# A change to a kernel

A Trainium2 kernel in raw Bass. Each change is traced through the code before it is run; then its result is given, and at the end why.

## The inputs

The reference program's inputs, by name, type and shape:

~~~text
x: float32 [3125, 256]
src: int32 [50000]
dst: int32 [50000]
L0_gnn_W1: float32 [3, 256, 256]
L0_gnn_b1: float32 [3, 256]
L0_gnn_W2: float32 [3, 256, 256]
L0_gnn_b2: float32 [3, 256]
L0_gnn_eps: float32 [3]
L0_gnn_gamma: float32 [3, 256]
L0_gnn_beta: float32 [3, 256]
L0_mix_w_qkv: float32 [256, 768]
L0_mix_b_qkv: float32 [768]
L0_mix_norm_g: float32 [256]
L0_mix_norm_b: float32 [256]
L0_mix_w_fc1: float32 [256, 768]
L0_mix_b_fc1: float32 [768]
L0_mix_w_fc2: float32 [768, 256]
L0_mix_b_fc2: float32 [256]
L0_ffn_router_w: float32 [8, 256]
L0_ffn_w1: float32 [8, 256, 256]
L0_ffn_b1: float32 [8, 256]
L0_ffn_w2: float32 [8, 256, 256]
L0_ffn_b2: float32 [8, 256]
~~~

## The kernel

This version passes the check below. Parts that the changes do not touch are left out, as marked.

~~~python
import concourse.bass as bass
from concourse import mybir
from contextlib import ExitStack
def pipelined(eng, steps, count, unroll=2, head=2):
    lag = max(l for l, _ in steps)
    start = -(-(lag + head) // unroll) * unroll
    end = count // unroll * unroll
    def peeled(i):
        for l, fn in steps:
            if 0 <= i - l < count:
                fn(i - l, (i - l) % unroll, (i - l) // unroll)
    if end - start < 2 * unroll:
        for i in range(count + lag):
            peeled(i)
        return
    for i in range(start):
        peeled(i)
    with eng.Fori(start // unroll, end // unroll) as turn:
        for u in range(unroll):
            for l, fn in steps:
                slot = (u - l) % unroll
                back = (u - l - slot) // unroll
                fn(turn * unroll + (u - l), slot, turn + back)
    for i in range(end, count + lag):
        peeled(i)
def graph_block_kernel(nc, x, src, dst, gW1, gb1, gW2, gb2, geps, ggamma, gbeta,
# ... lines 27 to 33 left out
    AX = mybir.AxisListType
    N, D = x.shape
    E = src.shape[0]
    L = gW1.shape[0]
    X = router_w.shape[0]
    F = w_fc1.shape[1]
    P = 125
    NT = N // P
    KD = D // 128
    KF = F // 128
    HD = 64
    ET = E // P
# ... lines 46 to 48 left out
    KW = 17
    WIN = 128 * KW
# ... lines 51 to 54 left out
    with ctx:
# ... lines 56 to 58 left out
        def sem(name):
            return ctx.enter_context(nc.semaphore(name))
        def sems(name, n=2):
            return [ctx.enter_context(nc.semaphore(f"{name}{i}")) for i in range(n)]
        ident = sb("ident", [128, 128])
        zT = sb("zT", [128, KD, N])
# ... lines 65 to 67 left out
        st = sb("st", [P, 2, 6])
        mv = sb("mv", [P, 2, 2])
        ve = sb("ve", [P, 2])
        rs = sb("rs", [P, 2])
        b1c = sb("b1c", [128, KD])
        sorted_ok = sb("sorted_ok", [1, 1])
        fast = sb("fast", [1, 1], i32)
        arena = sb("arena", [128, NT * NT * P // 2 + 1])
        work = sb("work", [128, 4864])
        def carve(area, at=0):
            where = [at]
            def take(parts, *shape, dt=fp32):
                n = 1
                for d in shape:
                    n *= d
                words = n if dt in (fp32, i32) else (n + 1) // 2
                v = area[0:parts, where[0]:where[0] + words]
                where[0] += words
                assert where[0] <= area.shape[1], (where, area.shape)
                if dt != fp32:
                    v = v.bitcast(dt)[:, 0:n]
                if len(shape) == 2:
                    v = v.rearrange("p (a b) -> p a b", a=shape[0])
                if len(shape) == 3:
                    v = v.rearrange("p (a b c) -> p a b c", a=shape[0], b=shape[1])
                return v
            return take
        table = arena[0:P, 0:NT * NT * P // 2 + 1].bitcast(fp16)[:, 0:NT * NT * P].rearrange(
            "p (j i d) -> p j i d", j=NT, i=NT)
        take = carve(work)
        tin = take(P, 2, D)
        xn = take(P, 2, D + 1)
        pre = take(P, 2, D)
        base = take(P, 2, D)
        res = take(P, 2, D)
        tTs = take(128, 2, KD, P)
        W1 = take(128, KD, D)
        W2 = take(128, KD, D)
        b2bc = take(P, D)
        gabc = take(P, D)
# ... lines 108 to 114 stand in the diff
        bqkv = take(1, 3 * D)
        bqcol = take(128, KD)
# ... lines 117 to 122 left out
        bf2 = take(P, D)
# ... lines 124 to 132 left out
        wqT = take(128, KD, D)
# ... lines 134 to 139 stand in the diff
        dst_next = take(P, 1, dt=i32)
        dst_nextf = take(P, 1)
        ones_col = take(P, ET)
        cmp_ = take(P, ET)
        cnt = take(P, NT)
        lo = take(1, NT + 1)
        span = take(1, NT)
        sflag = take(1, 4)
        start_f = take(1, NT)
        start_i = take(1, NT, dt=i32)
        wsrc = take(128, NT * KW, dt=i32)
        wdst = take(128, NT * KW, dt=i32)
# ... lines 152 to 157 left out
        take = carve(work)
# ... lines 159 to 175 left out
        take = carve(arena, (NT - 1) * NT * P // 2)
# ... lines 177 to 180 left out
        take = carve(arena)
# ... lines 182 to 188 left out
        take = carve(arena)
        tin3 = take(P, 2, D)
        gTe = take(128, 2, KD, P)
        tT = take(128, KD, N)
        acc = take(P, NT, D)
# ... lines 194 to 206 left out
        eb1 = take(128, X, KD)
# ... lines 208 to 214 stand in the diff
        s_hi, s_lo = sem("s_hi"), sem("s_lo")
        w_ld, w_pool, w_dve, w_pe, w_win = sem("w_ld"), sem("w_pool"), sem("w_dve"), sem("w_pe"), sem("w_win")
        b_oh, b_s2, b_s4, b_ov, b_rank, b_x = sem("b_oh"), sem("b_s2"), sem("b_s4"), sem("b_ov"), sem("b_rank"), sem("b_x")
        b_rk, b_or, b_v, b_vs, b_g, b_tab, b_ev = (sem("b_rk"), sem("b_or"), sem("b_v"), sem("b_vs"), sem("b_g"),
                                                   sem("b_tab"), sem("b_ev"))
        w_step, w_tri = sem("w_step"), sem("w_tri")
# ... lines 221 to 228 stand in the diff
        a_tab, a_iota, a_idx, a_oh, a_mm, a_add = (sem("a_tab"), sem("a_iota"), sem("a_idx"), sem("a_oh"),
                                                   sem("a_mm"), sem("a_add"))
        a_dst = sem("a_dst")
        a_row = sems("a_row")
        l_w, l_open = sem("l_w"), sem("l_open")
        l_ld = sems("l_ld"); l_st = sems("l_st")
        l_m1, l_re, l_m2, l_hb, l_pre = sem("l_m1"), sem("l_re"), sem("l_m2"), sem("l_hb"), sem("l_pre")
        l_bn, l_mv, l_ve, l_rs, l_nrm = sem("l_bn"), sem("l_mv"), sem("l_ve"), sem("l_rs"), sem("l_nrm")
        l_ga, l_be, l_h, l_hT, l_zT = sem("l_ga"), sem("l_be"), sem("l_h"), sem("l_hT"), sem("l_zT")
        e_w = sem("e_w")
        t_ld = sems("t_ld"); t_ld2 = sems("t_ld2")
        t_x2, t_bn, t_mv, t_ve, t_rs, t_t = (sem("t_x2"), sem("t_bn"), sem("t_mv"), sem("t_ve"), sem("t_rs"), sem("t_t"))
        t_acc, t_T, t_Ts, t_cp, t_lg, t_lgs = (sem("t_acc"), sem("t_T"), sem("t_Ts"), sem("t_cp"), sem("t_lg"), sem("t_lgs"))
        r_d, r_a, r_p = sem("r_d"), sem("r_a"), sem("r_p")
        c_sl, c_T, c_Ts, c_b, c_acc = sem("c_sl"), sem("c_T"), sem("c_Ts"), sem("c_b"), sem("c_acc")
        x_m1, x_g, x_m2, x_acc, x_out = sem("x_m1"), sem("x_g"), sem("x_m2"), sem("x_acc"), sem("x_out")
        past = {e.engine: sem(f"past_{n}") for n, e in (('sp', nc.sync), ('pe', nc.tensor), ('dve', nc.vector),
                                                        ('act', nc.scalar), ('pool', nc.gpsimd))}
# ... lines 247 to 252 stand in the diff
            return t[:, bass.ds(j, 1), :].rearrange("p a k -> p k a").broadcast_to([128, KW, NT])
# ... lines 254 to 263 stand in the diff
            sp.dma_start(bqcol[:, :], b_qkv[0:D].rearrange("(k p) -> p k", p=128)).then_inc(s_wld, 16)
# ... lines 265 to 269 left out
            sp.dma_start(bf2[:, :], b_fc2.rearrange("(a n) -> a n", a=1).broadcast_to([P, D])).then_inc(s_wld, 16)
# ... lines 271 to 302 stand in the diff
            sp.wait_ge(b_flag, 1)
            with sp.Fori(0, L) as l:
                sp.sem_inc(l_open, 1)
                sp.dma_start(W1[:, :, :], gW1[bass.ds(l, 1), :, :].rearrange("a (k p) n -> p (a k) n", p=128)).then_inc(l_w, 16)
                sp.dma_start(W2[:, :, :], gW2[bass.ds(l, 1), :, :].rearrange("a (k p) n -> p (a k) n", p=128)).then_inc(l_w, 16)
                sp.dma_start(b1c[:, :], gb1[bass.ds(l, 1), :].rearrange("a (k p) -> p (a k)", p=128)).then_inc(l_w, 16)
                sp.dma_start(b2bc[:, :], gb2[bass.ds(l, 1), :].broadcast_to([P, D])).then_inc(l_w, 16)
                sp.dma_start(gabc[:, :], ggamma[bass.ds(l, 1), :].broadcast_to([P, D])).then_inc(l_w, 16)
                sp.dma_start(bebc[:, :], gbeta[bass.ds(l, 1), :].broadcast_to([P, D])).then_inc(l_w, 16)
                def load_h(t, s, turn):
                    if not (isinstance(t, int) and t < 2):
                        sp.wait_ge(l_hb, l * NT + t - 1)
                    sp.dma_start(tin[:, s, :], h_dram[rows_of(t), :]).then_inc(l_ld[s], 16)
                def store_h(t, s, turn):
                    sp.wait_ge(l_h, l * NT + t + 1)
                    sp.dma_start(h_dram[rows_of(t), :], res[:, s, :]).then_inc(l_st[s], 16)
# ... lines 319 to 337 left out
            def load_t(t, s, turn):
                if not (isinstance(t, int) and t < 2):
                    sp.wait_ge(t_x2, t - 1)
                sp.dma_start(tin[:, s, :], h_dram[rows_of(t), :]).then_inc(t_ld[s], 16)
                sp.dma_start(tin3[:, s, :], acc_dram[rows_of(t), :]).then_inc(t_ld2[s], 16)
            pipelined(sp, [(0, load_t)], NT)
            def store_out(t, s, turn):
                sp.wait_ge(x_acc, X * (t + 1))
                sp.dma_start(out[rows_of(t), :], acc[:, bass.ds(t, 1), :].rearrange("p a d -> p (a d)")).then_inc(x_out, 16)
            pipelined(sp, [(0, store_out)], NT)
            sp.wait_ge(x_out, 16 * NT)
        @block.tensor
# ... lines 350 to 357 stand in the diff
                return isinstance(t, int) and t == NT - 1
            def norm_x(t, s, turn):
                pe.wait_ge(s_xn, t + 1)
                if not (isinstance(t, int) and t < 2):
                    pe.wait_ge(s_zT, t - 1)
                for k in range(KD):
                    i = nc.tensor.transpose(bank[s][:, k * P:(k + 1) * P], xn[:, s, k * 128:(k + 1) * 128], ident[0:P, 0:P])
                i.then_inc(s_xT, 1)
                for k in range(KD):
# ... lines 367 to 373 stand in the diff
            for k in range(KD):
                i = mm(bank[4][0:1, k * 128:(k + 1) * 128], lhsT=Gs[:, k, D:D + 1], rhs=ident[:, :], start=True, stop=True)
# ... lines 376 to 407 left out
            for m in range(KD):
                for a in range(KD):
                    mm(bank[m][:, a * 128:(a + 1) * 128], lhsT=wqT[:, a, m * 128:(m + 1) * 128], rhs=attnT[:, a, :],
                       start=True, stop=True)
            for a in range(KD):
                i = mm(bank[4][0:1, a * 128:(a + 1) * 128], lhsT=bqcol[:, a:a + 1], rhs=attnT[:, a, :], start=True, stop=True)
            i.then_inc(f_pe, 1)
# ... lines 415 to 427 stand in the diff
                    pe.wait_ge(m_pre, t)
                for k in range(KD):
                    i = mm(bank[2][0:P, 0:D], lhsT=tTs[:, s, k, :], rhs=Mw[:, k, :], start=(k == 0), stop=(k == KD - 1))
                i.then_inc(m_xf, 1)
            def mix_hT(t, s, turn):
                pe.wait_ge(m_hm, t + 1)
# ... lines 434 to 438 left out
            def mix_f1(t, s, turn):
# ... lines 440 to 442 left out
                for m in range(KF):
                    o = bank[4 + 2 * s + m // 4][:, m % 4 * P:(m % 4 + 1) * P]
                    for k in range(KD):
                        i = mm(o, lhsT=fc1[:, k, m * 128:(m + 1) * 128], rhs=hmT[:, s, k, :], start=(k == 0), stop=(k == KD - 1))
                i.then_inc(m_f1, 1)
            def mix_f2(t, s, turn):
                pe.wait_ge(m_g, t + 1)
                if not (isinstance(t, int) and t == 0):
                    pe.wait_ge(m_out, t)
# ... lines 452 to 458 stand in the diff
                if not (isinstance(j, int) and j < 2):
                    pe.wait_ge(b_x, j - 1)
                mm(bank[s][:, 0:KW * NT], lhsT=tri[:, :], rhs=OH[:, s, NT:], start=True, stop=False)
                for k in range(1, KW, 4):
                    i = mm(bank[s][:, k * NT:KW * NT], lhsT=ones16[:, :], rhs=S4[:, s, 0:(KW - k) * NT],
# ... lines 464 to 489 left out
            with pe.Fori(0, L) as l:
# ... lines 491 to 547 left out
                def h_T(t, s, turn):
                    pe.wait_ge(l_h, l * NT + t + 1)
                    if not (isinstance(t, int) and t < 2):
                        pe.wait_ge(l_zT, l * NT + t - 1)
                    for k in range(KD):
                        i = nc.tensor.transpose(bank[4 + s][:, k * P:(k + 1) * P], res[:, s, k * 128:(k + 1) * 128], ident[0:P, 0:P])
                    i.then_inc(l_hT, 1)
                pipelined(pe, [(7, h_T), (2, mlp2), (0, mlp1)], NT)
                pe.wait_ge(l_zT, (l + 1) * NT)
            pe.wait_ge(e_w, 16 * 9)
# ... lines 558 to 564 stand in the diff
            def tok_lg(t, s, turn):
                pe.wait_ge(t_Ts, t + 1)
                if not (isinstance(t, int) and t < 2):
                    pe.wait_ge(t_lgs, t - 1)
# ... lines 569 to 575 stand in the diff
                    pe.wait_ge(c_Ts, t - 1)
                nc.tensor.transpose(bank[4 + s][0:X, 0:P], cslot[:, s, :], ident[0:P, 0:P]).then_inc(c_T, 1)
            def cmb_b(t, s, turn):
                pe.wait_ge(c_Ts, t + 1)
# ... lines 580 to 586 stand in the diff
                s = e % 2
# ... lines 588 to 602 left out
            pipelined(pe, [(2, exp2), (0, exp1)], NT * X, unroll=X)
        @block.vector
        def _(dve):
            v = nc.vector
            v.memset(xn[:, :, D:D + 1], 1.0).then_inc(s_const, 1)
# ... lines 608 to 644 stand in the diff
            def norm(t, s, turn):
                dve.wait_ge(s_rs, t + 1)
                if not (isinstance(t, int) and t < 2):
# ... lines 648 to 659 stand in the diff
            i.then_inc(f_dve, 1)
# ... lines 661 to 680 left out
            v.tensor_scalar(amax[:, :], amax[:, :], -float(HD) ** -0.5, None, ALU.mult).then_inc(f_dve, 1)
# ... lines 682 to 691 left out
                v.tensor_copy(Mw[:, m, :], bank[m][:, 0:D])
# ... lines 693 to 703 stand in the diff
                dve.wait_ge(m_bn, t + 1)
                alone(dve)
                v.bn_aggr(mv[:, s, :], st[:, s, :]).then_inc(m_mv, 1)
            def mix_norm(t, s, turn):
                dve.wait_ge(m_rs, t + 1)
                if not (isinstance(t, int) and t < 2):
                    dve.wait_ge(m_hT, t - 1)
# ... lines 711 to 719 stand in the diff
            step(v.tensor_copy(wdf[:, :], wdst[:, :]))
            step(v.tensor_tensor(wdf[:, :], wdf[:, :], wbase[:, :], ALU.subtract))
            step(v.tensor_scalar(wt1[:, :], wdf[:, :], 0.0, None, ALU.is_ge))
            step(v.scalar_tensor_tensor(valid[:, :], wdf[:, :], float(P), wt1[:, :], ALU.is_lt, ALU.mult))
            step(v.tensor_scalar(wt1[:, :], wsf[:, :], 1.0 / P, -(0.5 - 0.5 / P), ALU.mult, ALU.add))
# ... lines 725 to 727 left out
            dve.wait_ge(m_out, NT)
            dve.wait_ge(m_st[0], 16 * (NT - NT // 2))
            dve.wait_ge(m_st[1], 16 * (NT // 2))
# ... lines 731 to 789 left out
            with dve.Fori(0, L) as l:
# ... lines 791 to 826 left out
                def pre_ln(t, s, turn):
# ... lines 828 to 831 left out
                    v.tensor_tensor(pre[:, s, :], bank[2 + s][0:P, 0:D], base[:, s, :], ALU.add).then_inc(l_pre, 1)
                def stats_ln(t, s, turn):
                    dve.wait_ge(l_pre, l * NT + t + 1)
                    v.bn_stats(st[:, s, :], pre[:, s, :]).then_inc(l_bn, 1)
                    dve.wait_ge(l_bn, l * NT + t + 1)
                    alone(dve)
                    v.bn_aggr(mv[:, s, :], st[:, s, :]).then_inc(l_mv, 1)
                def ln(t, s, turn):
# ... lines 840 to 842 left out
                    v.scalar_tensor_tensor(xn[:, s, 0:D], pre[:, s, :], mv[:, s, 0:1], gabc[:, :], ALU.subtract,
                                           ALU.mult).then_inc(l_nrm, 1)
                    dve.wait_ge(l_nrm, l * NT + t + 1)
                    v.scalar_tensor_tensor(xn[:, s, 0:D], xn[:, s, 0:D], rs[:, s:s + 1], bebc[:, :], ALU.mult,
                                           ALU.add).then_inc(l_be, 1)
# ... lines 848 to 856 stand in the diff
            def tok_n(t, s, turn):
                dve.wait_ge(t_rs, t + 1)
# ... lines 859 to 869 stand in the diff
                i.then_inc(r_d, 1)
# ... lines 871 to 898 left out
            v.tensor_tensor(comb[:, :, :], pr[:, :, :], wide(0), ALU.mult).then_inc(r_p, 1)
            def cmb_cp(t, s, turn):
                dve.wait_ge(c_T, t + 1)
# ... lines 902 to 914 stand in the diff
                s = e % 2
# ... lines 916 to 918 left out
                v.scalar_tensor_tensor(acc_of(n), bank[2 + s][0:P, 0:D],
                                       comb[:, bass.ds(n, 1), e:e + 1].rearrange("p a x -> p (a x)"),
                                       acc_of(n), ALU.mult, ALU.add).then_inc(x_acc, 1)
            pipelined(dve, [(0, exp_acc)], NT * X, unroll=X)
        @block.scalar
        def _(act):
            a = nc.scalar
            act.wait_ge(s_const, 5)
            def z0(t, s, turn):
                act.wait_ge(s_xT, t + 1)
                alone(act)
                a.activation(zT[:, :, rows_of(t)], bank[s][:, 0:KD * P].rearrange("p (k n) -> p k n", k=KD), ACT.Copy).then_inc(s_zT, 1)
            def high(t, s, turn):
# ... lines 932 to 938 stand in the diff
                    r = slice(hh * HD, (hh + 1) * HD)
                    i = a.activation(attn[r, b, r], bank[7][r, b * 128 + hh * HD:b * 128 + (hh + 1) * HD], ACT.Exp,
# ... lines 941 to 950 stand in the diff
                    act.wait_ge(m_f1, t - 1)
                a.activation(hmT[:, s, :, :], bank[1][:, 0:KD * P].rearrange("p (k n) -> p k n", k=KD), ACT.Copy).then_inc(m_hTs, 1)
            def mix_gelu(t, s, turn):
# ... lines 954 to 956 left out
                for m in range(KF):
# ... lines 958 to 964 stand in the diff
                    w = min(4, NT - 4 * g)
                    act.wait_ge(b_tab, j * NG + g + 1)
                    alone(act)
                    a.activation(table[:, bass.ds(j, 1), 4 * g:4 * g + w, :].rearrange("p a i d -> p (a i d)"),
                                 bank[4 + q][0:P, 0:w * P], ACT.Copy).then_inc(b_ev, 1)
            pipelined(act, [(0, evict)], NT)
            with act.Fori(0, L) as l:
# ... lines 972 to 979 left out
                def relu2(t, s, turn):
# ... lines 981 to 985 left out
                    a.activation(res[:, s, :], xn[:, s, 0:D], ACT.Relu).then_inc(l_h, 1)
                    act.wait_ge(l_h, l * NT + t + 1)
                    alone(act)
                    a.activation(part_of(t, 0), res[:, s, :], ACT.Copy).then_inc(l_hi, 1)
                def z_next(t, s, turn):
                    act.wait_ge(l_hT, l * NT + t + 1)
                    alone(act)
                    a.activation(zT[:, :, rows_of(t)], bank[4 + s][:, 0:KD * P].rearrange("p (k n) -> p k n", k=KD), ACT.Copy).then_inc(l_zT, 1)
                pipelined(act, [(8, z_next), (6, relu2), (1, relu1)], NT)
            def tok_Ts(t, s, turn):
# ... lines 996 to 1004 stand in the diff
            def exp_g(t, e, n):
# ... lines 1006 to 1014 left out
        def _(pool):
            g = nc.gpsimd
            g.memset(eps1[:, L:L + 1], 0.0).then_inc(s_eps, 1)
            g.memset(half[:, :], -0.5).then_inc(s_const, 1)
            g.memset(ones_row[:, :], 1.0)
            g.memset(ident[:, :], 0.0).then_inc(a_idx, 1)
# ... lines 1021 to 1024 left out
            def rsqrt(s, begin, mid, mid_n, end):
                alone(pool)
                g.tensor_scalar(ve[:, s:s + 1], mv[:, s, 1:2], EPS, None, ALU.add).then_inc(mid, 1)
                pool.wait_ge(mid, mid_n)
                g.tensor_tensor(rs[:, s:s + 1], ve[:, s:s + 1], half[0:P, :], ALU.pow).then_inc(end, 1)
            def norm_rs(t, s, turn):
                pool.wait_ge(s_mv, t + 1)
                rsqrt(s, s_mv, s_ve, t + 1, s_rs)
# ... lines 1033 to 1039 stand in the diff
                pool.wait_ge(m_ld[s], 16 * (turn + 1))
                if not (isinstance(t, int) and t < 2):
                    pool.wait_ge(m_pre, t - 1)
                g.tensor_tensor(base[:, s, :], tin[:, s, :], cbc[:, :], ALU.add).then_inc(m_xb, 1)
            def mix_rs(t, s, turn):
# ... lines 1045 to 1057 stand in the diff
            g.iota(iota1[:, :], pattern=[[1, 128]], base=1, channel_multiplier=0, allow_small_or_imprecise_dtypes=True)
            g.memset(OH[:, :, 0:NT], 0.0)
# ... lines 1060 to 1062 left out
            g.affine_select(out=tri[:, :], in_=tri[:, :], compare_op=ALU.is_gt, fill=0.0, base=0,
                            pattern=[[1, 128]], channel_multiplier=-1).then_inc(w_pool, 1)
            pool.wait_ge(w_pool, 3)
# ... lines 1066 to 1082 left out
            with pool.Fori(0, L) as l:
# ... lines 1084 to 1086 left out
                with pool.Else():
# ... lines 1088 to 1095 left out
                    for f in range(KD):
# ... lines 1097 to 1105 left out
                        if f:
                            pool.wait_ge(a_mm, (l * KD + f) * ET)
                        pipelined(pool, [(0, gather)], ET)
                pool.wait_ge(l_w, 96 * (l + 1))
                def hb(t, s, turn):
# ... lines 1111 to 1113 left out
                    g.tensor_tensor(base[:, s, :], tin[:, s, :], b2bc[:, :], ALU.add).then_inc(l_hb, 1)
# ... lines 1115 to 1117 left out
                def h_low(t, s, turn):
                    pool.wait_ge(l_hi, l * NT + t + 1)
                    alone(pool)
# ... lines 1121 to 1145 stand in the diff
                    pool.wait_ge(c_T, t - 1)
                alone(pool)
                g.tensor_copy(cslot[:, s, :], comb[:, bass.ds(t, 1), :].rearrange("p a x -> p (a x)")).then_inc(c_sl, 1)
            pipelined(pool, [(0, cmb_sl)], NT)
_INS = ['x', 'src', 'dst', 'L0_gnn_W1', 'L0_gnn_b1', 'L0_gnn_W2', 'L0_gnn_b2', 'L0_gnn_eps', 'L0_gnn_gamma',
# ... lines 1151 to 1172 left out
~~~

## The check

Each version is built for the chip and then run in the instruction-level simulator with its race detector on. The run must end, and the outputs must be finite and agree with the reference within bounds. A version can fail by a data race, a semaphore race, a deadlock, NaN or inf, wrong values, a read of memory that it has not written, or a refusal by the build. The simulator fills memory that was never written with NaN and refuses most reads of bytes that still belong to an earlier tile.

## Change 1, to the kernel above

~~~diff
--- before.py
+++ after.py
@@ -108,7 +108,6 @@
         bebc = take(P, D)
         take = carve(arena)
         ones_row = take(1, 128)
-        tin2 = take(P, 2, D)
         hmT = take(128, 2, KD, P)
         gT = take(128, 2, KF, P)
         wqkv = take(128, KD, 3 * D)
@@ -134,6 +133,8 @@
         Mw = take(128, KD, D)
         crow = take(1, D)
         cbc = take(P, D)
+        take = carve(arena, 13000)
+        x_all = take(P, NT, D)
         take = carve(arena, 20000)
         dst_all = take(P, ET, dt=i32)
         dst_allf = take(P, ET)
@@ -208,7 +209,7 @@
         eb2 = take(X, D)
         bank = [ctx.enter_context(nc.psum_tensor(f"bank{i}", [128, 512], fp32)) for i in range(8)]
         s_const, s_wld, s_eps = sem("s_const"), sem("s_wld"), sem("s_eps")
-        x_ld = sems("x_ld"); xn_st = sems("xn_st")
+        x_ld = sems("x_ld", 4); xn_st = sems("xn_st")
         s_bn, s_mv, s_ve, s_rs, s_xn = sem("s_bn"), sem("s_mv"), sem("s_ve"), sem("s_rs"), sem("s_xn")
         s_xT, s_zT, s_G = sem("s_xT"), sem("s_zT"), sem("s_G")
         f_pe, f_dve, f_act = sem("f_pe"), sem("f_dve"), sem("f_act")
@@ -221,8 +222,8 @@
         b_m, b_flag = sem("b_m"), sem("b_flag")
         d_mm = sem("d_mm")
         l_hi, l_lo = sem("l_hi"), sem("l_lo")
-        m_ld = sems("m_ld"); m_ldx = sems("m_ldx"); m_st = sems("m_st")
-        m_xT, m_xTs, m_xf, m_xb, m_pre = sem("m_xT"), sem("m_xTs"), sem("m_xf"), sem("m_xb"), sem("m_pre")
+        m_ld = sems("m_ld"); m_st = sems("m_st")
+        m_xTs, m_xf, m_xb, m_pre = sem("m_xTs"), sem("m_xf"), sem("m_xb"), sem("m_pre")
         m_bn, m_mv, m_ve, m_rs, m_hm = sem("m_bn"), sem("m_mv"), sem("m_ve"), sem("m_rs"), sem("m_hm")
         m_r1, m_res, m_hT, m_hTs, m_f1 = sem("m_r1"), sem("m_res"), sem("m_hT"), sem("m_hTs"), sem("m_f1")
         m_g, m_f2, m_out = sem("m_g"), sem("m_f2"), sem("m_out")
@@ -247,6 +248,10 @@
         x_t = x.rearrange("(t p) d -> t p d", p=P)
         def part_of(t, part):
             return Hs[:, bass.ds(t, 1), part, :].rearrange("p a d -> p (a d)")
+        def row_of(area, t):
+            return area[:, bass.ds(t, 1), :].rearrange("p a d -> p (a d)")
+        def acc_of(t):
+            return row_of(acc, t)
         def rows_of(t):
             return bass.ds(t * P, P)
         def over_tiles(t, j):
@@ -254,10 +259,15 @@
         block = ctx.enter_context(nc.Block())
         def alone(eng):
             eng.sem_inc(past[eng.engine], 1)
+        T_WIN = 10
         NW = 9
         NU = KD * NC
         @block.sync
         def _(sp):
+            x_at = 0
+            for n, (w, nth) in enumerate([(1, 0), (2, 1), (3, 2), (9, 3), (10, 3)]):
+                sp.dma_start(x_all[:, x_at:x_at + w, :], x[x_at * P:(x_at + w) * P, :].rearrange("(t p) d -> p t d", p=P)).then_inc(x_ld[nth], 16)
+                x_at += w
             sp.dma_start(eps1[:, 0:L], geps.rearrange("(a l) -> a l", a=1).broadcast_to([128, L])).then_inc(s_eps, 16)
             sp.dma_start(wqkv[:, :, :], w_qkv.rearrange("(k p) n -> p k n", p=128)).then_inc(s_wld, 16)
             sp.dma_start(bqkv[:, :], b_qkv.rearrange("(a n) -> a n", a=1)).then_inc(s_wld, 16)
@@ -271,32 +281,27 @@
             sp.dma_start(dst_all[:, :], dst.rearrange("(p t) -> p t", p=P)).then_inc(w_ld, 16)
             sp.wait_ge(w_pool, 1)
             sp.dma_start(dst_next[0:P - 1, :], dst[ET:E].rearrange("(p t) -> p t", t=ET)[:, 0:1]).then_inc(w_ld, 16)
-            def load_x(t, s, turn):
-                if not (isinstance(t, int) and t < 2):
-                    sp.wait_ge(s_xn, t - 1)
-                sp.dma_start(tin[:, s, :], x[rows_of(t), :]).then_inc(x_ld[s], 16)
             def store_xn(t, s, turn):
                 sp.wait_ge(s_xn, t + 1)
                 sp.dma_start(h_dram[rows_of(t), :], xn[:, s, 0:D]).then_inc(xn_st[s], 16)
-            pipelined(sp, [(0, load_x), (2, store_xn)], NT)
-            sp.wait_ge(w_dve, 3)
-            with sp.Fori(0, NT) as j:
-                at = sp.value_load(start_i[0:1, bass.ds(j, 1)], min_val=0, max_val=E - WIN)
-                sp.dma_start(wsrc[:, bass.ds(j * KW, KW)], src[bass.ds(at, WIN)].rearrange("(p k) -> p k", p=128)).then_inc(w_win, 16)
-                sp.dma_start(wdst[:, bass.ds(j * KW, KW)], dst[bass.ds(at, WIN)].rearrange("(p k) -> p k", p=128)).then_inc(w_win, 16)
+            pipelined(sp, [(0, store_xn)], NT)
             sp.wait_ge(xn_st[0], 16 * (NT - NT // 2))
             sp.wait_ge(xn_st[1], 16 * (NT // 2))
             def load_mix(t, s, turn):
                 if not (isinstance(t, int) and t < 2):
                     sp.wait_ge(m_xb, t - 1)
-                    sp.wait_ge(m_xT, t - 1)
-                    sp.wait_ge(m_res, t - 1)
                 sp.dma_start(tin[:, s, :], h_dram[rows_of(t), :]).then_inc(m_ld[s], 16)
-                sp.dma_start(tin2[:, s, :], x[rows_of(t), :]).then_inc(m_ldx[s], 16)
             def store_mix(t, s, turn):
                 sp.wait_ge(m_out, t + 1)
-                sp.dma_start(acc_dram[rows_of(t), :], pre[:, s, :]).then_inc(m_st[s], 16)
-            pipelined(sp, [(0, load_mix), (3, store_mix)], NT)
+                sp.dma_start(acc_dram[rows_of(t), :], res[:, s, :]).then_inc(m_st[s], 16)
+            def load_windows(t, s, turn):
+                if isinstance(t, int) and t == T_WIN:
+                    sp.wait_ge(w_dve, 3)
+                    with sp.Fori(0, NT) as j:
+                        at = sp.value_load(start_i[0:1, bass.ds(j, 1)], min_val=0, max_val=E - WIN)
+                        sp.dma_start(wsrc[:, bass.ds(j * KW, KW)], src[bass.ds(at, WIN)].rearrange("(p k) -> p k", p=128)).then_inc(w_win, 16)
+                        sp.dma_start(wdst[:, bass.ds(j * KW, KW)], dst[bass.ds(at, WIN)].rearrange("(p k) -> p k", p=128)).then_inc(w_win, 16)
+            pipelined(sp, [(11, store_mix), (3, load_windows), (0, load_mix)], NT)
             sp.wait_ge(m_st[0], 16 * (NT - NT // 2))
             sp.wait_ge(m_st[1], 16 * (NT // 2))
             sp.wait_ge(b_ev, NT * NG)
@@ -350,8 +355,6 @@
         def _(pe):
             mm = nc.tensor.matmul
             pe.wait_ge(s_const, 5)
-            pe.wait_ge(w_dve, 1)
-            mm(bank[4][0:1, 0:NT], lhsT=ones_col[:, 0:1], rhs=cnt[:, :], start=True, stop=True).then_inc(w_pe, 1)
             def first(t):
                 return isinstance(t, int) and t == 0
             def last(t):
@@ -367,7 +370,7 @@
                     i = mm(bank[2 + k][:, 0:D + 1], lhsT=xn[:, s, k * 128:(k + 1) * 128], rhs=xn[:, s, :],
                            start=first(t), stop=last(t))
                 i.then_inc(s_G, 1)
-            pipelined(pe, [(0, norm_x)], NT)
+            pipelined(pe, [(3, norm_x)], NT)
             pe.wait_ge(s_wld, 16 * NW)
             pe.wait_ge(s_zT, NT)
             pe.wait_ge(f_dve, 1)
@@ -415,13 +418,10 @@
             pe.wait_ge(f_dve, 9)
             mm(bank[6][0:P, 0:D], lhsT=ones_row[0:1, 0:P], rhs=crow[0:1, :], start=True, stop=True).then_inc(f_pe, 1)
             pe.wait_ge(f_dve, 10)
-            def mix_T(t, s, turn):
-                pe.wait_ge(m_ld[s], 16 * (turn + 1))
-                if not (isinstance(t, int) and t == 0):
-                    pe.wait_ge(m_xTs, t)
-                for k in range(KD):
-                    i = nc.tensor.transpose(bank[0][:, k * P:(k + 1) * P], tin[:, s, k * 128:(k + 1) * 128], ident[0:P, 0:P])
-                i.then_inc(m_xT, 1)
+            def mix_count(t, s, turn):
+                if isinstance(t, int) and t == T_WIN:
+                    pe.wait_ge(w_dve, 1)
+                    mm(bank[0][0:1, 0:NT], lhsT=ones_col[:, 0:1], rhs=cnt[:, :], start=True, stop=True).then_inc(w_pe, 1)
             def mix_xf(t, s, turn):
                 pe.wait_ge(m_xTs, t + 1)
                 if not (isinstance(t, int) and t == 0):
@@ -452,7 +452,7 @@
                 for k in range(KF):
                     i = mm(bank[3][0:P, 0:D], lhsT=gT[:, s, k, :], rhs=fc2[:, k, :], start=(k == 0), stop=(k == KF - 1))
                 i.then_inc(m_f2, 1)
-            pipelined(pe, [(0, mix_T), (0, mix_xf), (1, mix_hT), (1, mix_f1), (2, mix_f2)], NT)
+            pipelined(pe, [(10, mix_f2), (8, mix_f1), (6, mix_hT), (2, mix_xf), (2, mix_count)], NT)
             pe.wait_ge(m_out, NT)
             def rank(j, s, turn):
                 pe.wait_ge(b_s4, j + 1)
@@ -558,7 +558,7 @@
             def tok_T(t, s, turn):
                 pe.wait_ge(t_t, t + 1)
                 if not (isinstance(t, int) and t < 2):
-                    pe.wait_ge(t_Ts, t - 1)
+                    pe.wait_ge(t_cp, t - 1)
                 for k in range(KD):
                     i = nc.tensor.transpose(bank[s][:, k * P:(k + 1) * P], xn[:, s, k * 128:(k + 1) * 128], ident[0:P, 0:P])
                 i.then_inc(t_T, 1)
@@ -569,7 +569,7 @@
                 for k in range(KD):
                     i = mm(bank[2 + s][0:P, 0:X], lhsT=tTs[:, s, k, :], rhs=rwT[:, k, :], start=(k == 0), stop=(k == KD - 1))
                 i.then_inc(t_lg, 1)
-            pipelined(pe, [(0, tok_T), (1, tok_lg)], NT)
+            pipelined(pe, [(6, tok_lg), (4, tok_T)], NT)
             def cmb_T(t, s, turn):
                 pe.wait_ge(c_sl, t + 1)
                 if not (isinstance(t, int) and t < 2):
@@ -580,7 +580,7 @@
                 if not (isinstance(t, int) and t < 2):
                     pe.wait_ge(c_acc, t - 1)
                 mm(bank[6 + s][0:P, 0:D], lhsT=combT[:, s, :], rhs=eb2[:, :], start=True, stop=True).then_inc(c_b, 1)
-            pipelined(pe, [(0, cmb_T), (1, cmb_b)], NT)
+            pipelined(pe, [(3, cmb_b), (1, cmb_T)], NT)
             pe.wait_ge(e_w, 16 * 9)
             pe.wait_ge(t_cp, NT)
             def exp1(t, e, n):
@@ -608,37 +608,11 @@
             v.memset(grow[0:1, D:D + 1], float(N)).then_inc(s_const, 1)
             dve.wait_ge(s_eps, 17)
             v.tensor_scalar(eps1[:, :], eps1[:, :], 1.0, None, ALU.add).then_inc(s_const, 1)
-            n_w = [0]
-            def step(i):
-                n_w[0] += 1
-                i.then_inc(w_step, 1)
-                dve.wait_ge(w_step, n_w[0])
-            dve.wait_ge(w_ld, 32)
-            dve.wait_ge(w_pool, 2)
-            v.memset(ones_col[:, :], 1.0)
-            v.tensor_copy(dst_nextf[:, :], dst_next[:, :])
-            step(v.tensor_copy(dst_allf[:, :], dst_all[:, :]))
-            for j in range(1, NT):
-                step(v.scalar_tensor_tensor(cmp_[:, :], dst_allf[:, :], float(j * P), ones_col[:, :], ALU.is_lt, ALU.mult,
-                                            accum_out=cnt[:, j - 1:j]))
-            step(v.tensor_tensor(cmp_[:, 0:ET - 1], dst_allf[:, 0:ET - 1], dst_allf[:, 1:ET], ALU.is_gt))
-            step(v.tensor_tensor(cmp_[:, ET - 1:ET], dst_allf[:, ET - 1:ET], dst_nextf[:, :], ALU.is_gt))
-            v.reduce_sum(cnt[:, NT - 1:NT], cmp_[:, :], AX.X).then_inc(w_dve, 1)
-            dve.wait_ge(w_pe, 1)
-            step(v.memset(lo[0:1, 0:1], 0.0))
-            step(v.memset(lo[0:1, NT:NT + 1], float(E)))
-            step(v.tensor_copy(lo[0:1, 1:NT], bank[4][0:1, 0:NT - 1]))
-            step(v.tensor_copy(sflag[0:1, 0:1], bank[4][0:1, NT - 1:NT]))
-            step(v.tensor_scalar(start_f[0:1, :], lo[0:1, 0:NT], float(E - WIN), None, ALU.min))
-            step(v.tensor_copy(start_i[0:1, :], start_f[0:1, :]))
-            step(v.tensor_tensor(span[0:1, :], lo[0:1, 1:NT + 1], lo[0:1, 0:NT], ALU.subtract))
-            step(v.reduce_max(sflag[0:1, 1:2], span[0:1, :], AX.X))
-            step(v.tensor_scalar(sflag[0:1, 2:3], sflag[0:1, 1:2], float(WIN), None, ALU.is_le))
-            step(v.tensor_scalar(sflag[0:1, 3:4], sflag[0:1, 0:1], 0.5, None, ALU.is_lt))
-            v.tensor_tensor(sorted_ok[0:1, :], sflag[0:1, 2:3], sflag[0:1, 3:4], ALU.mult).then_inc(w_dve, 2)
             def stats(t, s, turn):
-                dve.wait_ge(x_ld[s], 16 * (turn + 1))
-                v.bn_stats(st[:, s, :], tin[:, s, :]).then_inc(s_bn, 1)
+                early = isinstance(t, int) and t < 6
+                dve.wait_ge(x_ld[(0 if t == 0 else 1 if t < 3 else 2) if early else 3], 16 if early else 32)
+                alone(dve)
+                v.bn_stats(st[:, s, :], row_of(x_all, t)).then_inc(s_bn, 1)
                 dve.wait_ge(s_bn, t + 1)
                 alone(dve)
                 v.bn_aggr(mv[:, s, :], st[:, s, :]).then_inc(s_mv, 1)
@@ -648,12 +622,13 @@
                     dve.wait_ge(s_G, t - 1)
                     dve.wait_ge(xn_st[s], 16 * turn)
                     dve.wait_ge(s_lo, t - 1)
-                v.tensor_scalar(xn[:, s, 0:D], tin[:, s, :], mv[:, s, 0:1], rs[:, s:s + 1], ALU.subtract, ALU.mult).then_inc(s_xn, 1)
+                alone(dve)
+                v.tensor_scalar(xn[:, s, 0:D], row_of(x_all, t), mv[:, s, 0:1], rs[:, s:s + 1], ALU.subtract, ALU.mult).then_inc(s_xn, 1)
             def low(t, s, turn):
                 dve.wait_ge(s_hi, t + 1)
                 v.tensor_tensor(part_of(t, 1), xn[:, s, 0:D], part_of(t, 0), ALU.subtract).then_inc(s_lo, 1)
             dve.wait_ge(s_const, 5)
-            pipelined(dve, [(0, stats), (1, norm), (2, low)], NT)
+            pipelined(dve, [(4, low), (2, norm), (0, stats)], NT)
             dve.wait_ge(s_G, NT)
             for k in range(KD):
                 i = v.tensor_copy(Gs[:, k, :], bank[2 + k][:, 0:D + 1])
@@ -693,11 +668,47 @@
             v.tensor_copy(crow[0:1, :], bank[4][0:1, 0:D]).then_inc(f_dve, 1)
             dve.wait_ge(f_pe, 8)
             v.tensor_copy(cbc[:, :], bank[6][0:P, 0:D]).then_inc(f_dve, 1)
+            n_w = [0]
+            def step(i):
+                n_w[0] += 1
+                i.then_inc(w_step, 1)
+                dve.wait_ge(w_step, n_w[0])
+            dve.wait_ge(w_ld, 32)
+            dve.wait_ge(w_pool, 2)
+            v.memset(ones_col[:, :], 1.0)
+            v.tensor_copy(dst_nextf[:, :], dst_next[:, :])
+            step(v.tensor_copy(dst_allf[:, :], dst_all[:, :]))
+            def below(t, s, turn):
+                if isinstance(t, int) and t < T_WIN:
+                    for j in range(1 + t * NT // T_WIN, 1 + (t + 1) * NT // T_WIN):
+                        if j < NT:
+                            step(v.scalar_tensor_tensor(cmp_[:, :], dst_allf[:, :], float(j * P), ones_col[:, :], ALU.is_lt,
+                                                        ALU.mult, accum_out=cnt[:, j - 1:j]))
+                if isinstance(t, int) and t == T_WIN:
+                    step(v.tensor_tensor(cmp_[:, 0:ET - 1], dst_allf[:, 0:ET - 1], dst_allf[:, 1:ET], ALU.is_gt))
+                    step(v.tensor_tensor(cmp_[:, ET - 1:ET], dst_allf[:, ET - 1:ET], dst_nextf[:, :], ALU.is_gt))
+                    v.reduce_sum(cnt[:, NT - 1:NT], cmp_[:, :], AX.X).then_inc(w_dve, 1)
+            def starts(t, s, turn):
+                if not (isinstance(t, int) and t == T_WIN):
+                    return
+                dve.wait_ge(w_pe, 1)
+                step(v.memset(lo[0:1, 0:1], 0.0))
+                step(v.memset(lo[0:1, NT:NT + 1], float(E)))
+                step(v.tensor_copy(lo[0:1, 1:NT], bank[0][0:1, 0:NT - 1]))
+                step(v.tensor_copy(sflag[0:1, 0:1], bank[0][0:1, NT - 1:NT]))
+                step(v.tensor_scalar(start_f[0:1, :], lo[0:1, 0:NT], float(E - WIN), None, ALU.min))
+                step(v.tensor_copy(start_i[0:1, :], start_f[0:1, :]))
+                step(v.tensor_tensor(span[0:1, :], lo[0:1, 1:NT + 1], lo[0:1, 0:NT], ALU.subtract))
+                step(v.reduce_max(sflag[0:1, 1:2], span[0:1, :], AX.X))
+                step(v.tensor_scalar(sflag[0:1, 2:3], sflag[0:1, 1:2], float(WIN), None, ALU.is_le))
+                step(v.tensor_scalar(sflag[0:1, 3:4], sflag[0:1, 0:1], 0.5, None, ALU.is_lt))
+                v.tensor_tensor(sorted_ok[0:1, :], sflag[0:1, 2:3], sflag[0:1, 3:4], ALU.mult).then_inc(w_dve, 2)
             def mix_pre(t, s, turn):
                 dve.wait_ge(m_xf, t + 1)
                 dve.wait_ge(m_xb, t + 1)
                 if not (isinstance(t, int) and t < 2):
-                    dve.wait_ge(m_st[s], 16 * turn)
+                    dve.wait_ge(m_res, t - 1)
+                    dve.wait_ge(m_hm, t - 1)
                 v.tensor_tensor(pre[:, s, :], bank[2][0:P, 0:D], base[:, s, :], ALU.add).then_inc(m_pre, 1)
                 dve.wait_ge(m_pre, t + 1)
                 v.bn_stats(st[:, s, :], pre[:, s, :]).then_inc(m_bn, 1)
@@ -711,9 +722,11 @@
                 v.tensor_scalar(xn[:, s, 0:D], pre[:, s, :], mv[:, s, 0:1], rs[:, s:s + 1], ALU.subtract, ALU.mult).then_inc(m_hm, 1)
             def mix_out(t, s, turn):
                 dve.wait_ge(m_f2, t + 1)
-                dve.wait_ge(m_res, t + 1)
-                v.tensor_tensor(pre[:, s, :], bank[3][0:P, 0:D], res[:, s, :], ALU.add).then_inc(m_out, 1)
-            pipelined(dve, [(2, mix_out), (0, mix_pre), (0, mix_norm)], NT)
+                if not (isinstance(t, int) and t < 2):
+                    dve.wait_ge(m_st[s], 16 * turn)
+                alone(dve)
+                v.tensor_tensor(res[:, s, :], bank[3][0:P, 0:D], row_of(x_all, t), ALU.add).then_inc(m_out, 1)
+            pipelined(dve, [(11, mix_out), (5, mix_norm), (3, mix_pre), (3, starts), (2, below)], NT)
             W = NT * KW
             dve.wait_ge(w_win, 32 * NT)
             step(v.tensor_copy(wsf[:, :], wsrc[:, :]))
@@ -848,9 +861,15 @@
                 dve.wait_ge(a_add, (l + 1) * NU)
                 dve.wait_ge(l_w, 96 * (l + 1))
                 pipelined(dve, [(5, ln), (3, pre_ln), (3, stats_ln)], NT)
+            def x2(t, s, turn):
+                dve.wait_ge(t_ld[s], 16 * (turn + 1))
+                dve.wait_ge(t_ld2[s], 16 * (turn + 1))
+                alone(dve)
+                v.tensor_tensor(acc_of(t), tin[:, s, :], tin3[:, s, :], ALU.add).then_inc(t_x2, 1)
             def tok_st(t, s, turn):
                 dve.wait_ge(t_x2, t + 1)
-                v.bn_stats(st[:, s, :], pre[:, s, :]).then_inc(t_bn, 1)
+                alone(dve)
+                v.bn_stats(st[:, s, :], acc_of(t)).then_inc(t_bn, 1)
                 dve.wait_ge(t_bn, t + 1)
                 alone(dve)
                 v.bn_aggr(mv[:, s, :], st[:, s, :]).then_inc(t_mv, 1)
@@ -859,11 +878,13 @@
                 if not (isinstance(t, int) and t < 2):
                     dve.wait_ge(t_T, t - 1)
                     dve.wait_ge(t_acc, t - 1)
-                v.tensor_scalar(xn[:, s, 0:D], pre[:, s, :], mv[:, s, 0:1], rs[:, s:s + 1], ALU.subtract, ALU.mult).then_inc(t_t, 1)
+                alone(dve)
+                v.tensor_scalar(xn[:, s, 0:D], acc_of(t), mv[:, s, 0:1], rs[:, s:s + 1], ALU.subtract, ALU.mult).then_inc(t_t, 1)
             def tok_l(t, s, turn):
                 dve.wait_ge(t_lg, t + 1)
                 v.tensor_copy(lg[:, bass.ds(t, 1), :].rearrange("p a x -> p (a x)"), bank[2 + s][0:P, 0:X]).then_inc(t_lgs, 1)
-            pipelined(dve, [(0, tok_st), (1, tok_n), (3, tok_l)], NT)
+            dve.wait_ge(l_zT, L * NT)
+            pipelined(dve, [(7, tok_l), (3, tok_n), (0, x2), (0, tok_st)], NT)
             n_r = [2]
             def done(i):
                 n_r[0] += 1
@@ -902,13 +923,11 @@
                 if not (isinstance(t, int) and t < 2):
                     dve.wait_ge(c_b, t - 1)
                 v.tensor_copy(combT[:, s, :], bank[4 + s][0:X, 0:P]).then_inc(c_Ts, 1)
-            def acc_of(t):
-                return acc[:, bass.ds(t, 1), :].rearrange("p a d -> p (a d)")
             def cmb_acc(t, s, turn):
                 dve.wait_ge(c_b, t + 1)
                 v.tensor_tensor(acc_of(t), acc_of(t), bank[6 + s][0:P, 0:D], ALU.add).then_inc(c_acc, 1)
             dve.wait_ge(t_acc, NT)
-            pipelined(dve, [(0, cmb_cp), (1, cmb_acc)], NT)
+            pipelined(dve, [(4, cmb_acc), (2, cmb_cp)], NT)
             dve.wait_ge(c_acc, NT)
             dve.wait_ge(r_p, 1)
             def exp_acc(t, e, n):
@@ -932,7 +951,7 @@
                 act.wait_ge(s_xn, t + 1)
                 alone(act)
                 a.activation(part_of(t, 0), xn[:, s, 0:D], ACT.Copy).then_inc(s_hi, 1)
-            pipelined(act, [(0, high), (0, z0)], NT)
+            pipelined(act, [(4, z0), (3, high)], NT)
             act.wait_ge(f_dve, 6)
             for b in range(KD):
                 for hh in range(2):
@@ -941,10 +960,10 @@
                                      bias=amax[r, b:b + 1], scale=float(HD) ** -0.5, accum_out=asum[r, b:b + 1])
             i.then_inc(f_act, 1)
             def mix_xTs(t, s, turn):
-                act.wait_ge(m_xT, t + 1)
                 if not (isinstance(t, int) and t < 2):
                     act.wait_ge(m_xf, t - 1)
-                a.activation(tTs[:, s, :, :], bank[0][:, 0:KD * P].rearrange("p (k n) -> p k n", k=KD), ACT.Copy).then_inc(m_xTs, 1)
+                alone(act)
+                a.activation(tTs[:, s, :, :], zT[:, :, rows_of(t)], ACT.Copy).then_inc(m_xTs, 1)
             def mix_hTs(t, s, turn):
                 act.wait_ge(m_hT, t + 1)
                 if not (isinstance(t, int) and t < 2):
@@ -958,7 +977,8 @@
                     i = a.activation(gT[:, s, m, :], bank[4 + 2 * s + m // 4][:, m % 4 * P:(m % 4 + 1) * P], ACT.Gelu,
                                      bias=b1p[:, m:m + 1])
                 i.then_inc(m_g, 1)
-            pipelined(act, [(0, mix_xTs), (1, mix_hTs), (1, mix_gelu)], NT)
+            act.wait_ge(s_zT, NT)
+            pipelined(act, [(9, mix_gelu), (7, mix_hTs), (1, mix_xTs)], NT)
             def evict(j, s, turn):
                 for g in range(NG):
                     q = (s * NG + g) % 2
@@ -996,9 +1016,12 @@
                 act.wait_ge(t_T, t + 1)
                 if not (isinstance(t, int) and t < 2):
                     act.wait_ge(t_lg, t - 1)
-                    act.wait_ge(t_cp, t - 1)
-                a.activation(tTs[:, s, :, :], bank[s][:, 0:KD * P].rearrange("p (k n) -> p k n", k=KD), ACT.Copy).then_inc(t_Ts, 1)
-            pipelined(act, [(0, tok_Ts)], NT)
+                alone(act)
+                transposed = bank[s][:, 0:KD * P].rearrange("p (k n) -> p k n", k=KD)
+                a.activation(tTs[:, s, :, :], transposed, ACT.Copy).then_inc(t_Ts, 1)
+                a.activation(tT[:, :, rows_of(t)], transposed, ACT.Copy).then_inc(t_cp, 1)
+            act.wait_ge(l_zT, L * NT)
+            pipelined(act, [(5, tok_Ts)], NT)
             act.wait_ge(r_d, 5)
             a.activation(pr[:, :, :], lg[:, :, :], ACT.Exp).then_inc(r_a, 1)
             act.wait_ge(e_w, 16 * 9)
@@ -1033,7 +1056,7 @@
             g.memset(dst_next[:, :], N).then_inc(w_pool, 1)
             g.iota(wbase[:, :].rearrange("p (j k) -> p j k", k=KW), pattern=[[P, NT], [0, KW]], base=0, channel_multiplier=0,
                    allow_small_or_imprecise_dtypes=True).then_inc(w_pool, 1)
-            pipelined(pool, [(0, norm_rs)], NT)
+            pipelined(pool, [(1, norm_rs)], NT)
             pool.wait_ge(f_dve, 10)
             pool.wait_ge(s_wld, 16 * NW)
             def mix_xb(t, s, turn):
@@ -1045,13 +1068,15 @@
                 pool.wait_ge(m_mv, t + 1)
                 rsqrt(s, m_mv, m_ve, t + 1, m_rs)
             def mix_res(t, s, turn):
-                pool.wait_ge(m_ldx[s], 16 * (turn + 1))
-                if not (isinstance(t, int) and t < 2):
-                    pool.wait_ge(m_out, t - 1)
-                g.tensor_tensor(res[:, s, :], pre[:, s, :], bf2[:, :], ALU.add).then_inc(m_r1, 1)
+                pool.wait_ge(m_pre, t + 1)
+                alone(pool)
+                g.tensor_tensor(row_of(x_all, t), row_of(x_all, t), pre[:, s, :], ALU.add).then_inc(m_res, 1)
+            def mix_r1(t, s, turn):
+                alone(pool)
+                g.tensor_tensor(row_of(x_all, t), row_of(x_all, t), bf2[:, :], ALU.add).then_inc(m_r1, 1)
                 pool.wait_ge(m_r1, t + 1)
-                g.tensor_tensor(res[:, s, :], res[:, s, :], tin2[:, s, :], ALU.add).then_inc(m_res, 1)
-            pipelined(pool, [(0, mix_xb), (0, mix_rs), (0, mix_res)], NT)
+                alone(pool)
+            pipelined(pool, [(4, mix_rs), (4, mix_res), (0, mix_r1), (0, mix_xb)], NT)
             pool.wait_ge(w_dve, 4)
             g.iota(iota25[:, 0:NT], pattern=[[1, NT]], base=0, channel_multiplier=0, allow_small_or_imprecise_dtypes=True)
             g.iota(iota0[:, :], pattern=[[1, 128]], base=0, channel_multiplier=0, allow_small_or_imprecise_dtypes=True)
@@ -1121,25 +1146,14 @@
                     g.tensor_tensor(part_of(t, 1), res[:, s, :], part_of(t, 0), ALU.subtract).then_inc(l_lo, 1)
                 pipelined(pool, [(7, h_low), (4, ln_rs), (2, hb)], NT)
             pool.wait_ge(l_zT, L * NT)
-            def x2(t, s, turn):
-                pool.wait_ge(t_ld[s], 16 * (turn + 1))
-                pool.wait_ge(t_ld2[s], 16 * (turn + 1))
-                if not (isinstance(t, int) and t < 2):
-                    pool.wait_ge(t_acc, t - 1)
-                    pool.wait_ge(t_t, t - 1)
-                g.tensor_tensor(pre[:, s, :], tin[:, s, :], tin3[:, s, :], ALU.add).then_inc(t_x2, 1)
             def tok_rs(t, s, turn):
                 pool.wait_ge(t_mv, t + 1)
                 rsqrt(s, t_mv, t_ve, t + 1, t_rs)
             def tok_acc(t, s, turn):
                 pool.wait_ge(t_t, t + 1)
-                g.tensor_tensor(acc[:, bass.ds(t, 1), :].rearrange("p a d -> p (a d)"), pre[:, s, :], xn[:, s, 0:D],
-                                ALU.add).then_inc(t_acc, 1)
-            def tok_cp(t, s, turn):
-                pool.wait_ge(t_Ts, t + 1)
                 alone(pool)
-                g.tensor_copy(tT[:, :, rows_of(t)], tTs[:, s, :, :]).then_inc(t_cp, 1)
-            pipelined(pool, [(0, x2), (0, tok_rs), (1, tok_acc), (2, tok_cp)], NT)
+                g.tensor_tensor(acc_of(t), acc_of(t), xn[:, s, 0:D], ALU.add).then_inc(t_acc, 1)
+            pipelined(pool, [(4, tok_acc), (2, tok_rs)], NT)
             pool.wait_ge(r_p, 1)
             def cmb_sl(t, s, turn):
                 if not (isinstance(t, int) and t < 2):
~~~

### Trace

1. Hunks in order.
- Arena: `tin2` goes; `x_all` is carved at 13000.
- Semaphores: `x_ld` becomes four; `m_ldx` and `m_xT` go.
- Helpers `row_of`, `acc_of`; `T_WIN = 10`.
- SP: five bulk loads of x; `store_xn` alone; `res` is stored instead of `pre`; the window loads move into `load_windows` at lag 3.
- PE: the count matmul moves from bank 4 ahead of the norm to bank 0 inside `mix_count`; `mix_T` goes; lags change for norm, mix, token and combine.
- DVE: counting is split into `below` and `starts` inside the mix pipeline; stats and norm read `x_all`; `mix_out` writes `res`; `x2` moves here from Pool; lags change.
- ACT: `mix_xTs` reads `zT`; `tok_Ts` also writes `tT`; lags change.
- Pool: `mix_res` and `mix_r1` update `x_all` in place; `tok_cp` and `x2` go; lags change.

2. Sizes. The x loads have widths 1+2+3+9+10 = 25, so NT = 25 for x to be covered. If D = 256, `x_all` takes 25*256 = 6400 words from 13000 to 19400, below 20000. Does the region carved from 0 stay under 13000? Several of its lines are left out, so the sum cannot be formed; this stays open.

3. Do the x loads reach `stats` in time? `x_ld[0]` covers tile 0, `[1]` tiles 1 and 2, `[2]` tiles 3 to 5, and `[3]` the other 19 in two DMAs. The wait `16 if early else 32` takes the full count in each case. With lag 4, `start` is 6, so tiles 0 to 5 are Python integers in the peeled part and tile 6 onward takes `x_ld[3]` at 32. The Trainium skill's page on DMA engines says only the full 16 per DMA means all data landed; 32 for two DMAs is the full count of both. That holds.

4. Norm pipeline, trip i = 8: DVE runs low(4), norm(6), stats(8). norm(6) reads `mv` slot 0, then stats(8) rewrites it. Pool's read of `mv` for tile 6 is closed by norm(6) waiting `s_rs` at 7. `xn` slot 0 is rewritten by norm(6) after `s_G` 5, `xn_st[0]` 48 and `s_lo` 5, and low(4) was issued just before. ACT runs z0(4), then high(5) in that trip, and low(4) needs only high(4). PE norm_x(4) needs `s_xn` 5 and `s_zT` 3. No cycle appears here.

5. Mix loads and early waits. Pool waits `f_dve` 10, which follows all of the norm's DVE reads of `x_all`, before `mix_r1` writes it. `mix_xb(t)` waits `m_pre` at t-1; `mix_pre(t-2)` needs `m_res` and `m_hm` at t-3, which Pool's `mix_res(t-4)` and `mix_rs(t-4)`, issued earlier in the same Pool trip, supply. No cycle.

6. The one-shot pieces test `isinstance(t, int) and t == T_WIN`, so each must meet t = 10 in a peeled trip. Is that true on every engine? `pipelined` computes `start = -(-(lag + head) // unroll) * unroll`, with head 2 and unroll 2.
- DVE: the list's greatest lag is 11. -(13)//2 = -7, so start is 14 and end is 24. `below` has lag 2 and reaches t = 10 at i = 12; `starts` has lag 3 and reaches it at i = 13. Both are below 14, so both are emitted.
- SP: lag 11, start 14. `load_windows` at lag 3 reaches t = 10 at i = 13. Emitted.
- PE: `[(10, mix_f2), (8, mix_f1), (6, mix_hT), (2, mix_xf), (2, mix_count)]`. The greatest lag is 10, -(12)//2 = -6, start is 12. Peeled trips are i = 0 to 11, so `mix_count` sees the integers 0 to 9. Tile 10 falls at i = 12, the first trip of the `Fori`.

7. What does the PE `Fori` pass? `fn(turn * unroll + (u - l), slot, turn + back)`, where `turn` is the loop variable of `eng.Fori`, a runtime value. The code's own guards `not (isinstance(t, int) and t < 2)` rely on t not being an int there. So inside the loop `mix_count` emits nothing. The tail is `range(24, 35)`; with lag 2 and count 25 the integers passed are 22, 23 and 24. Ten never comes. Is the peel-all branch taken instead? `end - start` is 24 - 12 = 12, not below 4, so no. The matmul into `bank[0][0:1, 0:NT]` with `.then_inc(w_pe, 1)` is therefore never issued.

8. Can anything else raise `w_pe`? The earlier matmul carrying it was deleted by this diff (`mm(bank[4][0:1, 0:NT] ... .then_inc(w_pe, 1)`). Some PE lines are left out, but PE code after the mix pipeline sits behind `pe.wait_ge(m_out, NT)`, which the stuck DVE cannot satisfy. Printed lines show no other producer.

9. Who is held? DVE at i = 13 runs mix_out(2), mix_norm(8), mix_pre(10), then `starts(10)` with `dve.wait_ge(w_pe, 1)`. The value stays 0. DVE stops, so `w_dve` stays at 1 and SP blocks at `sp.wait_ge(w_dve, 3)` in its own trip 13. `m_pre` stays at 11, so Pool and PE stall in turn. The chain has no exit.

10. A later place: `mix_out` drops its wait on `m_res` and reads `row_of(x_all, t)`. For t up to 22, `mix_pre(t+2)` waits `m_res` at t+1 earlier on DVE. For t = 23, `mix_rs(24)` follows `mix_res(23)` on Pool, and the chain to `m_f2` carries it. For t = 24, `mix_rs(24)` is issued before `mix_res(24)`, so the chain through `m_rs`, `m_hm` and `m_f2` does not cover the Pool write. That is a possible race on tile 24, but DVE never gets past trip 13.

11. Weighing. The missing `w_pe` increment is certain on every schedule and comes at trip 13, ahead of the possible tile-24 race. The arena overlap in step 2 is unproven. The forecast is that the run hangs with DVE waiting on `w_pe`.

Verdict before the run: it deadlocks (chance of passing: 3 in 100).

### Result

The version deadlocked.

~~~text
DeadlockException: Deadlock detected!
simulate(): machine quiescent with 39 timeline(s) still parked — deadlock:
  core 0 I-139: parked on SemWait { wait: SyncWait { sync_type: semaphore, id: 124, ant_name: Some("w_dve"), wait_mode: sem_ge_imm, wait_value: Some(3), wait_reg: None }, receive_overhead_ns: 0 }
  core 0 I-3813: parked on SemWait { wait: SyncWait { sync_type: semaphore, id: 125, ant_name: Some("w_pe"), wait_mode: sem_ge_imm, wait_value: Some(1), wait_reg: None }, receive_overhead_ns: 7 }
  core 0 I-5988: parked on SemWait { wait: SyncWait { sync_type: semaphore, id: 164, ant_name: Some("m_f1"), wait_mode: sem_ge_reg, wait_value: None, wait_reg: Some("Activation_tmp_5984") }, receive_overhead_ns: 4 }
  core 0 I-7095: parked on SemWait { wait: SyncWait { sync_type: semaphore, id: 148, ant_name: Some("m_ld1"), wait_mode: sem_ge_reg, wait_value: None, wait_reg: Some("Pool_tmp_7055") }, receive_overhead_ns: 8 }
[cut]
~~~

## Trying a fix

Steps 6 to 9 found it: I-3813 parks on `w_pe` at 1 and I-139 on `w_dve` at 3, because `mix_count` never meets integer 10. PE must peel trip 12; `head=3` keeps its lags. Step 10's dropped `m_res` wait also returns in `mix_out`.

~~~diff
--- before.py
+++ after.py
@@ -453,5 +453,5 @@
                     i = mm(bank[3][0:P, 0:D], lhsT=gT[:, s, k, :], rhs=fc2[:, k, :], start=(k == 0), stop=(k == KF - 1))
                 i.then_inc(m_f2, 1)
-            pipelined(pe, [(10, mix_f2), (8, mix_f1), (6, mix_hT), (2, mix_xf), (2, mix_count)], NT)
+            pipelined(pe, [(10, mix_f2), (8, mix_f1), (6, mix_hT), (2, mix_xf), (2, mix_count)], NT, head=3)
             pe.wait_ge(m_out, NT)
             def rank(j, s, turn):
@@ -723,4 +723,5 @@
             def mix_out(t, s, turn):
                 dve.wait_ge(m_f2, t + 1)
+                dve.wait_ge(m_res, t + 1)
                 if not (isinstance(t, int) and t < 2):
                     dve.wait_ge(m_st[s], 16 * turn)
~~~

With `head=3` the PE start is 14, so trip 12 emits the count matmul after `mix_xf(10)`. DVE reaches `below(10)` without it, raises `w_dve`, then passes `starts(10)`. The `m_res` wait orders tile 24's Pool write before `mix_out(24)`; `mix_res` needs only `m_pre`, so no cycle is added. The open risk is the arena below word 13000 and the later phases, which the hang hid. Chance of passing: 83 in 100.

The patched version failed with a data race.

~~~text
RaceCondition: Single-core race (core 0)
WRITE(mv) without proper synchronization with prior op READ(mv) which is Pool instruction #595, but this WRITE is only synchronized with Pool instructions through #594.
Prior Instruction I-7814 :  PL TensorScalarPtr out=[dt.float32@ve_set:[[2, 125], [1, 1]]] in=[dt.float32@mv_set+1:[[4, 125], [1, 1]], 0.00001] op0=AluOpType.add reverse0=False op1=AluOpType.bypass reverse1=False apply_transpose=False is_tensor_scalar_addr=False is_scalar_tensor_tensor=False is_tensor_tensor_scan=False negate_second_output=False  update:S[t_ve]++1
Current Instruction I-5326 : DVE BNStatsAggregate out=[dt.float32@mv_set:[[4, 125], [1, 2]]] in=[dt.float32@st_set:[[12, 125], [1, 6]]]  update:S[t_mv]++1
~~~

### A second try, on top of the first

The first fault is gone: the deadlock no longer appears, and a second fault that it hid now shows in the token pass. Pool #595 is `rsqrt`, reading `mv` and raising `t_ve`; I-5326 is the `bn_aggr` of `tok_st`, raising `t_mv` and synchronized with Pool only through #594. The change gave `tok_n` lag 3 and `tok_st` lag 0. In trip t, `tok_n(t-3)` waits `t_rs` only at t-2, then `tok_st(t)` rewrites the slot of t-2. Neither `tok_rs(t-2)` nor `tok_n(t-2)` need have read it. Two slots allow distance 2 at most, as the norm (2, 0), mix (5, 3) and layer (5, 3) lists keep. Lag 2 puts `tok_n(t-2)`, with its wait on `t_rs` at t-1, before that write, and guards `rs` too.

~~~diff
--- before.py
+++ after.py
@@ -886,5 +886,5 @@
                 v.tensor_copy(lg[:, bass.ds(t, 1), :].rearrange("p a x -> p (a x)"), bank[2 + s][0:P, 0:X]).then_inc(t_lgs, 1)
             dve.wait_ge(l_zT, L * NT)
-            pipelined(dve, [(7, tok_l), (3, tok_n), (0, x2), (0, tok_st)], NT)
+            pipelined(dve, [(7, tok_l), (2, tok_n), (0, x2), (0, tok_st)], NT)
             n_r = [2]
             def done(i):
~~~

`tok_n(t-2)` now holds DVE until Pool has read `mv` for t-2, and itself reads the slot before `tok_st(t)` writes it. `t_mv` then orders the next `rs` write after that read. `tok_n(u)` also needs `t_T` and `t_acc` at u-1, which PE and Pool supply from tile u-2 without needing `tok_n(u)`, so no cycle appears. The greatest lag stays 7. Remaining risk lies in the router and combine phases, not yet shown clean. Chance of passing: 87 in 100.

The patched version passed the check.

The passing run confirms all three patched lines together; it was not run on a chip. The patch cures both faults. That the `m_res` wait in `mix_out` is needed rests on step 10's reading of the code, since no run tested it alone. `tok_n` gives up one trip of its distance from `tok_st`.

## Why change 1 failed

The first deciding rule comes from the code: a piece keyed to one integer tile exists only if that tile is peeled on its engine. Before the change, the count matmul and its waiters stood in straight-line code outside the pipelines, so no peeled range decided whether they were issued. `head=3` raises the PE `start` to 14, and tile 10 is then an integer for `mix_count`. A chip would hang too (not run), since no increment of `w_pe` in the program can be reached before that wait passes.

The second rule is that of a buffer with two slots: the reader of tile t-2 has to stand before the writer of tile t. The kernel before the change had `(0, tok_st), (1, tok_n)`, a distance of one. At distance 3 `tok_n(t-2)` runs in trip t+1, when its `mv` slot already holds tile t's statistics. So the program would also normalize with the wrong mean, whatever the order of Pool's read. Lag 2, listed ahead of `tok_st`, is the largest that is safe.

The trace in hindsight. The forecast was right. Steps 6 and 7 decided it: PE `start` 12 against DVE and SP 14.

Step 9 errs in "`m_pre` stays at 11, so Pool and PE stall in turn". The value 11 is right, but the message has a Pool wait parked on `m_ld1`: `mix_xb(13)` likely wants 112 where the loads of the six odd tiles 1 to 11 gave 96, and its `m_ld` wait precedes its `m_pre` wait. PE likely stops at `mix_f2(4)`, on `pe.wait_ge(m_out, t)`.

Step 10's race on tile 24 was not reached, and no run reported it. The patched version has `dve.wait_ge(m_res, t + 1)`, which orders that read.

The trace walked the lags of the norm in step 4 but not those of the token pass, and so missed the race on `mv`. The hang hid it.

Step 2's doubt rested on left-out lines; the patched version keeps that carve, so this check finds no harmful overlap there.

To carry over. When one-shot work is keyed to an integer tile inside pipelines that peel only some trips, compute each engine's peeled range from its own greatest lag and confirm that the producer is emitted as well as the waiters. When lags change, also compare the distance between each slot's writer and its last reader with the number of slots.
